# A change to a kernel

A Trainium2 kernel in raw Bass. Each change is traced through the code before it is run; then its result is given, and at the end why.

## The kernel

This version passes the check below. Parts that the changes do not touch are left out, as marked.

~~~python
import concourse.bass as bass
from concourse import mybir
from contextlib import ExitStack
F32 = mybir.dt.float32
F16 = mybir.dt.float16
I32 = mybir.dt.int32
U32 = mybir.dt.uint32
ALU = mybir.AluOpType
ACT = mybir.ActivationFunctionType
AX = mybir.AxisListType.X
P = 128
TAPS = 9
OFFS = 27
OPAD = 32
RB = 4
TILE = 128
MACRO = 4
MPX = TILE * MACRO
CORNERS = 4
PAIR = 2
SLOTS = 3
GN_EPS = 1e-5
BN_EPS = 1e-5
WRANGE = 64.0
GROUP = 8
class Shapes:
    def __init__(self, x):
        self.B, self.C, self.H, self.W = x.shape
        self.KC = self.C // P
        self.HW = self.H * self.W
        self.NB = self.H // RB
        self.BPX = RB * self.W
        self.BT = self.BPX // TILE
        self.NT = self.B * self.HW // TILE
        self.NM = self.NT // MACRO
        self.TH, self.TW = self.H + 1, self.W + 1
# ... lines 37 to 43 stand in the diff
    def __call__(self, instruction):
        self.at += 1
        instruction.then_inc(self.sem, 1)
        self.eng.wait_ge(self.sem, self.at)
class Tools:
    def __init__(self, nc, sh, keep):
        self.nc, self.sh, self.keep = nc, sh, keep
    def sem(self, name):
        return self.keep.enter_context(self.nc.semaphore(name))
    def sb(self, name, shape, dt, stack=None):
        return (stack or self.keep).enter_context(self.nc.sbuf_tensor(name, shape, dt))
    def ps(self, name, shape, dt, stack):
        return stack.enter_context(self.nc.psum_tensor(name, shape, dt))
def open_count(t, K, eng, sem):
    i, K.opened = K.opened, K.opened + 1
    eng.dma_start(K.opening[0:1, i * P:(i + 1) * P], K.dram["ident"][0:1, :]).then_inc(sem, 16)
def newton_rsqrt(dve, link, v, root, out, tmp):
    link(dve.reciprocal(out, root))
    link(dve.tensor_tensor(tmp, out, out, ALU.mult))
    link(dve.tensor_tensor(tmp, tmp, v, ALU.mult))
    link(dve.tensor_scalar(tmp, tmp, -0.5, 1.5, ALU.mult, ALU.add))
    link(dve.tensor_tensor(out, out, tmp, ALU.mult))
def phase_constants(t, K, dram):
    nc, sh = t.nc, t.sh
    loaded, zero_ready, zeroed = t.sem("const_loaded"), t.sem("zero_ready"), t.sem("border_zeroed")
    rows = sh.TH
    with ExitStack() as st:
        zeros = t.sb("zeros", [P, 2 * sh.C], F32, st)
        block = st.enter_context(nc.Block())
        @block.vector
        def _(dve):
            dve.memset(zeros[:, :], 0.0).then_inc(zero_ready, 1)
        @block.sync
        def _(sp):
            n = 0
            for dst, src in ((K.ident, dram["ident"]), (K.gmat, dram["gmat"]), (K.fold, dram["fold"])):
                sp.dma_start(dst[:, :], src).then_inc(loaded, 16)
                n += 16
            sp.wait_ge(zero_ready, 1)
            z = 0
            for b in range(sh.B):
                tab = dram["table"][b * sh.TH * sh.TW:(b + 1) * sh.TH * sh.TW, :].rearrange(
                    "(y x) (s c) -> y x s c", x=sh.TW, c=sh.C)
                for slot, (dy, dx) in enumerate(((0, 0), (1, 0), (0, 1), (1, 1))):
                    sp.dma_start(tab[dy * sh.H, :, slot, :], zeros[0:sh.TW, 0:sh.C]).then_inc(zeroed, 16)
                    sp.dma_start(tab[1 - dy:1 - dy + sh.H, dx * sh.W, slot, :],
                                 zeros[0:sh.H, 0:sh.C]).then_inc(zeroed, 16)
                    z += 32
            sp.wait_ge(loaded, n)
            sp.wait_ge(zeroed, z)
    assert rows <= P
def phase_input_stats(t, K, x):
    nc, sh = t.nc, t.sh
# ... lines 97 to 99 left out
    with ExitStack() as st:
        xin = [t.sb(f"stat_in{i}", [P, sh.CH], F32, st) for i in range(2)]
        block = st.enter_context(nc.Block())
        @block.sync
        def _(sp):
            with sp.Fori(0, sh.B * sh.KC) as bk:
                for c in range(sh.NCH):
                    sp.wait_ge(used, bk * sh.NCH + (c + 1))
                    sp.dma_start(xin[c % 2][:, :], src[bk, :, c * sh.CH:(c + 1) * sh.CH])\
                        .then_inc(loaded[c % 2], 16)
        @block.vector
        def _(dve):
            dve.sem_inc(used, 2)
            with dve.Fori(0, sh.B * sh.KC) as bk:
                for c in range(sh.NCH):
                    dve.wait_ge(loaded[c % 2], bk * (8 * sh.NCH) + 16 * (c // 2 + 1))
                    for j in range(sh.CH // 512):
                        i = dve.bn_stats(K.xstats[:, bk, c * (sh.CH // 512) + j, :],
                                         xin[c % 2][:, j * 512:(j + 1) * 512])
                    i.then_inc(used, 1)
def phase_group_norm(t, K, tag):
    nc, sh = t.nc, t.sh
    n = sh.B * sh.KC
    dve_step = t.sem(f"gn_step{tag}")
# ... lines 124 to 126 left out
    with ExitStack() as st:
# ... lines 128 to 136 left out
        block = st.enter_context(nc.Block())
        @block.vector
        def _(dve):
            link = Link(dve, dve_step)
            for i in range(n):
                link(dve.bn_aggr(mv[:, i, :], K.xstats[:, i, :, :].rearrange("p a b -> p (a b)")))
            dve.tensor_copy(mean[:, :], mv[:, :, 0]).then_inc(mean_ready, 1)
            dve.wait_ge(mean_summed, 1)
            link(dve.tensor_copy(gmean[:, :], ps_mean[:, 0:n]))
            link(dve.tensor_tensor(dev[:, :], mean[:, :], gmean[:, :], ALU.subtract))
            link(dve.tensor_tensor(dev[:, :], dev[:, :], dev[:, :], ALU.mult))
            dve.tensor_tensor(dev[:, :], dev[:, :], mv[:, :, 1], ALU.add).then_inc(var_ready, 1)
            dve.wait_ge(var_summed, 1)
            dve.tensor_scalar(var[:, :], ps_var[:, 0:n], GN_EPS, None, ALU.add).then_inc(root_asked, 1)
            dve.wait_ge(root_done, 1)
            newton_rsqrt(dve, link, var[:, :], root[:, :], K.gscale[:, :], tmp[:, :])
            link(dve.tensor_tensor(tmp[:, :], gmean[:, :], K.gscale[:, :], ALU.mult))
            dve.tensor_scalar(K.gshift[:, :], tmp[:, :], -1.0, None, ALU.mult)
        @block.tensor
        def _(pe):
            pe.wait_ge(mean_ready, 1)
            pe.matmul(ps_mean[:, 0:n], K.gmat[:, :], mean[:, :], start=True, stop=True).then_inc(mean_summed, 1)
            pe.wait_ge(var_ready, 1)
            pe.matmul(ps_var[:, 0:n], K.gmat[:, :], dev[:, :], start=True, stop=True).then_inc(var_summed, 1)
        @block.scalar
        def _(act):
            act.wait_ge(root_asked, 1)
            act.activation(root[:, :], var[:, :], ACT.Sqrt).then_inc(root_done, 1)
def phase_weights(t, K, w, tag):
    nc, sh = t.nc, t.sh
    nd, no = sh.KC * TAPS * sh.C, sh.KC * TAPS * OFFS
    wd_loaded, wo_loaded, small_loaded = (t.sem(f"{n}_loaded{tag}") for n in ("wd", "wo", "small"))
    dve_step = t.sem(f"w_step{tag}")
    max_ready, max_done = t.sem(f"w_max_ready{tag}"), t.sem(f"w_max_done{tag}")
    with ExitStack() as st:
# ... lines 172 to 176 left out
        block = st.enter_context(nc.Block())
        wo3 = wo[:, :].rearrange("p (a o) -> p a o", o=OFFS)
        @block.sync
        def _(sp):
            sp.dma_start(wd[:, :].rearrange("p (k n) -> p k n", k=sh.KC),
                         w["w_dcn"].rearrange("(k p) t o -> p k (t o)", p=P)).then_inc(wd_loaded, 16)
            sp.dma_start(wo[:, :].rearrange("p (k n) -> p k n", k=sh.KC),
                         w["w_off"].rearrange("(k p) t o -> p k (t o)", p=P)).then_inc(wo_loaded, 16)
            for j in range(sh.BT):
                sp.dma_start(K.boff[:, j, :], w["b_off"].rearrange("(a n) -> a n", a=1)
                             .to_broadcast([P, OFFS])).then_inc(small_loaded, 16)
            for i, name in enumerate(K.vec_names):
                sp.dma_start(K.vecs[:, i, :], w[name]).then_inc(small_loaded, 16)
            sp.wait_ge(small_loaded, 16 * (sh.BT + len(K.vec_names)))
        @block.vector
        def _(dve):
            link = Link(dve, dve_step)
# ... lines 194 to 199 left out
            dve.wait_ge(max_done, 1)
            link(dve.tensor_scalar(K.unscale[:, :], gmax[:, :], 1e-30, 1.0 / WRANGE, ALU.max, ALU.mult))
            link(dve.reciprocal(inv[:, :], K.unscale[:, :]))
            link(dve.tensor_scalar(K.woh[:, :, 0:OFFS], wo3, inv[:, 1:2], None, ALU.mult))
            dve.scalar_tensor_tensor(K.wol[:, :, 0:OFFS], wo3, inv[:, 1:2], K.woh[:, :, 0:OFFS],
                                     ALU.mult, ALU.subtract)
            link(dve.tensor_scalar(K.wdh[:, :], wd[:, :], inv[:, 0:1], None, ALU.mult))
            dve.scalar_tensor_tensor(K.wdl[:, :], wd[:, :], inv[:, 0:1], K.wdh[:, :], ALU.mult, ALU.subtract)
        @block.gpsimd
        def _(pool):
            pool.wait_ge(max_ready, 2)
            pool.partition_all_reduce(gmax[:, :], amax[:, :], P, bass.bass_isa.ReduceOp.max).then_inc(max_done, 1)
def phase_prepare(t, K, x, table, tag):
# ... lines 213 to 222 stand in the diff
    conv_done = t.sem(f"off_conv{tag}")
# ... lines 224 to 229 stand in the diff
    with ExitStack() as st:
        raw = [t.sb(f"raw{i}{tag}", [P, KC, HR, W], F32, st) for i in range(2)]
        xn = [t.sb(f"xn{i}{tag}", [P, KC, HR, W], F32, st) for i in range(2)]
        xh = [t.sb(f"xh{i}{tag}", [P, KC, HR, W + 2], F16, st) for i in range(2)]
# ... lines 234 to 258 stand in the diff
            act.sem_inc(om_copied, 2)
            def copy_offsets(n, par):
# ... lines 261 to 269 stand in the diff
                    i = act.activation(xn[par][:, k, lo:hi, :], raw[par][:, k, lo:hi, :], ACT.Identity,
                                       bias=K.gshift[:, bass.ds(b * KC + k, 1)],
                                       scale=K.gscale[:, bass.ds(b * KC + k, 1)])
# ... lines 273 to 278 stand in the diff
                if not top:
# ... lines 280 to 311 stand in the diff
                                          xh[par][:, k, lo:hi, 1:W + 1], ALU.subtract)
                i.then_inc(low_done, 1)
                dve.wait_ge(turned, n + 3)
                dve.wait_ge(written[par], n * 32 + (16 - 32 * par))
# ... lines 316 to 324 stand in the diff
        def _(pe):
            pe.sem_inc(turned, 2)
            pe.sem_inc(conv_done, 2)
            pe.sem_inc(om_turned, 2)
            pe.wait_ge(pads, 1)
            def turn_offsets(n, par):
                pe.wait_ge(om_copied, n + 3)
                pe.wait_ge(om_done, n + 1)
                for j in range(sh.BT):
# ... lines 334 to 350 stand in the diff
                        g = q % 4
                        ky, kx = tap // 3, tap % 3
                        i = pe.matmul(ps_om[par][g * OPAD:(g + 1) * OPAD, 0:sh.BPX],
                                      wt[:, k * TAPS + tap, :],
                                      xt[par][:, k, ky:ky + RB, kx:kx + W],
                                      start=(pas == 0 and q < 4), stop=(pas == 2 and q >= len(terms) - 4))
                i.then_inc(conv_done, 1)
                if bottom:
                    turn_offsets(n, par)
            blocks(pe, turn_and_convolve)
        @block.sync
# ... lines 362 to 368 stand in the diff
                                 .rearrange("r x c -> x r c"), stage[par][:, :, :]).then_inc(written[par], 16)
# ... lines 370 to 421 stand in the diff
    SPI = 2 * TAPS
    gathered = [[t.sem(f"gathered{i}_{j}{tag}") for j in range(MACRO // PAIR)] for i in range(SLOTS)]
    idx_ready = t.sem(f"idx_ready{tag}")
    corner0 = t.sem(f"corner0{tag}")
    mixed = t.sem(f"mixed{tag}")
    sampled = t.sem(f"sampled{tag}")
    turned = t.sem(f"s_turned{tag}")
    high_done = t.sem(f"s_high{tag}")
    low_done = t.sem(f"s_low{tag}")
    convolved = t.sem(f"convolved{tag}")
    evacuated = t.sem(f"evacuated{tag}")
    finished = t.sem(f"finished{tag}")
    stored = [t.sem(f"stored{i}{tag}") for i in range(2)]
    res_loaded = [t.sem(f"res_loaded{i}{tag}") for i in range(2)] if residual is not None else None
    MPI = sh.HW // MPX
    def by_pixel(a):
        return a.rearrange("b (k p) h w -> b p k (h w)", p=P)
    with ExitStack() as st:
        G = [t.sb(f"G{i}{tag}", [P, MACRO, CORNERS * C], F32, st) for i in range(SLOTS)]
        acc = [t.sb(f"acc{i}{tag}", [P, MACRO, C], F32, st) for i in range(2)]
        sh_ = [t.sb(f"samp_h{i}{tag}", [P, KC, MPX], F16, st) for i in range(2)]
        sl_ = [t.sb(f"samp_l{i}{tag}", [P, KC, MPX], F16, st) for i in range(2)]
        outs = [t.sb(f"outs{i}{tag}", [P, KC, MPX], F32, st) for i in range(2)]
        idxs = [t.sb(f"idxs{i}{tag}", [P, MACRO, TAPS], U32, st) for i in range(2)]
        res = [t.sb(f"res{i}{tag}", [P, KC, MPX], F32, st) for i in range(2)] if residual is not None else None
        ps_t = [t.ps(f"ps_t{i}{tag}", [P, KC, MPX], F32, st) for i in range(2)]
        ps_o = [t.ps(f"ps_o{i}{tag}", [P, KC, MPX], F32, st) for i in range(2)]
        block = st.enter_context(nc.Block())
        @block.gpsimd
        def _(pool):
            with pool.Fori(0, sh.NM // 2) as it:
                for s in range(SPI):
                    n, mp, tap, slot = it * SPI + s, s // TAPS, s % TAPS, s % SLOTS
                    if tap == 0:
                        pool.wait_ge(idx_ready, it * 2 + (mp + 1))
                    for j in range(MACRO):
                        if j % PAIR == 0:
                            pool.wait_ge(sampled, n * MACRO + (j + PAIR))
                            pool.nop(nofuse=True)
                        pool.indirect_dma_start(
                            G[slot][:, j, :], None, table,
                            bass.IndirectOffsetOnAxis(idxs[mp][:, j, tap:tap + 1], 0))\
                            .then_inc(gathered[slot][j // PAIR], 16)
        def weight(it, s, j, corner):
            tile = it * (2 * MACRO) + (s // TAPS * MACRO + j)
            return K.wts[:, bass.ds(tile, 1), s % TAPS, corner]
        @block.scalar
        def _(act):
            act.sem_inc(evacuated, 2)
            def high(it, s):
                n, par = it * SPI + s, s % 2
                act.wait_ge(turned, n + 3)
                act.wait_ge(convolved, n + 1)
                act.activation(sh_[par][:, :, :], ps_t[par][:, :, :], ACT.Copy).then_inc(high_done, 1)
            def evacuate(it, mp):
                m = it * 2 + mp
                act.wait_ge(convolved, it * SPI + (mp + 1) * TAPS + 2)
# ... lines 479 to 488 left out
            with act.Fori(0, sh.NM // 2) as it:
                for s in range(SPI):
                    n, slot, par = it * SPI + s, s % SLOTS, s % 2
                    act.wait_ge(turned, n + 1)
# ... lines 493 to 506 left out
        def _(dve):
            dve.sem_inc(sampled, SLOTS * MACRO)
            dve.sem_inc(low_done, 2)
            dve.sem_inc(finished, 2)
            def stage_rows(tile, mp):
                dve.tensor_copy(idxs[mp][:, :, :], K.idx[:, tile, :]).then_inc(idx_ready, 1)
            def low(it, s):
                n, par = it * SPI + s, s % 2
                dve.wait_ge(high_done, n + 1)
                dve.tensor_tensor(sl_[par][:, :, :], ps_t[par][:, :, :], sh_[par][:, :, :], ALU.subtract)\
                    .then_inc(low_done, 1)
# ... lines 518 to 528 left out
            with dve.Fori(0, sh.NM // 2) as it:
                for s in range(SPI):
                    n, slot, par = it * SPI + s, s % SLOTS, s % 2
                    if s % TAPS == 0:
                        dve.wait_ge(sampled, (n + SLOTS) * MACRO)
                        stage_rows(bass.ds(it * (2 * MACRO) + (s // TAPS + 1) * MACRO, MACRO),
                                   (s // TAPS + 1) % 2)
                    for pair in range(MACRO // PAIR):
                        for corner in range(1, CORNERS):
                            for half in range(PAIR):
                                j = pair * PAIR + half
                                if corner == 1:
                                    dve.wait_ge(corner0, n * MACRO + j + 1)
                                else:
                                    dve.wait_ge(mixed, (n * (MACRO // PAIR) + pair) * (2 * PAIR)
                                                + ((corner - 2) * PAIR + half + 1))
                                dve.scalar_tensor_tensor(
                                    acc[par][:, j, :], G[slot][:, j, corner * C:(corner + 1) * C],
                                    weight(it, s, j, corner), acc[par][:, j, :], ALU.mult, ALU.add)\
                                    .then_inc(sampled if corner == CORNERS - 1 else mixed, 1)
# ... lines 549 to 555 left out
        def _(pe):
            pe.sem_inc(turned, 2)
            pe.sem_inc(convolved, 2)
            def turn(it, s):
                n, par = it * SPI + s, s % 2
                pe.wait_ge(sampled, (n + 1 + SLOTS) * MACRO)
                pe.wait_ge(low_done, n + 1)
# ... lines 563 to 566 left out
                i.then_inc(turned, 1)
            def convolve(it, s):
                n, par, mp, tap = it * SPI + s, s % 2, s // TAPS, s % TAPS
                pe.wait_ge(low_done, n + 3)
                if tap == 0:
                    pe.wait_ge(evacuated, it * 2 + (mp + 1))
                for o in range(KC):
                    for k in range(KC):
                        at = (k * TAPS + tap) * C + o * P
# ... lines 576 to 587 left out
        def _(sp):
            for mp in range(2):
                open_count(t, K, sp, stored[mp])
            with sp.Fori(0, sh.B) as b:
                with sp.Fori(0, MPI // 2) as q:
                    for mp in range(2) if residual is not None else ():
                        sp.wait_ge(finished, b * MPI + q * 2 + (mp + 1))
# ... lines 595 to 597 left out
                    for mp in range(2):
                        sp.wait_ge(evacuated if residual is None else finished, b * MPI + q * 2 + (mp + 3))
                        sp.dma_start(by_pixel(dst)[b, :, :, bass.ds(q * (2 * MPX) + mp * MPX, MPX)],
                                     outs[mp][:, :, :]).then_inc(stored[mp], 16)
            for mp in range(2):
                sp.wait_ge(stored[mp], 16 * (sh.NM // 2) + 16)
def phase_out_scale(t, K, running, tag):
    nc, sh = t.nc, t.sh
    v = {name: K.vecs[:, i, :] for i, name in enumerate(K.vec_names)}
    un = K.unscale[:, 0:1]
    dve_step = t.sem(f"os_step{tag}")
    root_asked, root_done = t.sem(f"os_root_asked{tag}"), t.sem(f"os_root_done{tag}")
    with ExitStack() as st:
# ... lines 611 to 614 left out
        block = st.enter_context(nc.Block())
        @block.vector
        def _(dve):
            link = Link(dve, dve_step)
            if not running:
                link(dve.memset(tmp[:, :], 1.0))
                dve.tensor_scalar(K.oscale[:, :], tmp[:, :], un, None, ALU.mult)
                dve.tensor_copy(K.oshift[:, :], v["b_dcn"])
                return
            dve.tensor_scalar(var[:, :], v["bn_var"], BN_EPS, None, ALU.add).then_inc(root_asked, 1)
            dve.wait_ge(root_done, 1)
            newton_rsqrt(dve, link, var[:, :], root[:, :], inv[:, :], tmp[:, :])
            link(dve.tensor_tensor(inv[:, :], inv[:, :], v["gamma"], ALU.mult))
            dve.tensor_scalar(K.oscale[:, :], inv[:, :], un, None, ALU.mult)
            link(dve.tensor_tensor(tmp[:, :], v["b_dcn"], v["bn_mean"], ALU.subtract))
            link(dve.tensor_tensor(tmp[:, :], tmp[:, :], inv[:, :], ALU.mult))
            dve.tensor_tensor(K.oshift[:, :], tmp[:, :], v["beta"], ALU.add)
        @block.scalar
        def _(act):
            if running:
                act.wait_ge(root_asked, 1)
                act.activation(root[:, :], var[:, :], ACT.Sqrt).then_inc(root_done, 1)
def phase_batch_norm(t, K, tag):
    nc, sh = t.nc, t.sh
    v = {name: K.vecs[:, i, :] for i, name in enumerate(K.vec_names)}
    dve_step = t.sem(f"bn_step{tag}")
    root_asked, root_done = t.sem(f"bn_root_asked{tag}"), t.sem(f"bn_root_done{tag}")
    with ExitStack() as st:
# ... lines 643 to 646 left out
        block = st.enter_context(nc.Block())
        @block.vector
        def _(dve):
            link = Link(dve, dve_step)
            for k in range(sh.KC):
                link(dve.bn_aggr(mv[:, k, :], K.ystats[:, k, :, :].rearrange("p a b -> p (a b)")))
            dve.tensor_scalar(var[:, :], mv[:, :, 1], BN_EPS, None, ALU.add).then_inc(root_asked, 1)
            dve.wait_ge(root_done, 1)
            newton_rsqrt(dve, link, var[:, :], root[:, :], K.bscale[:, :], tmp[:, :])
            link(dve.tensor_tensor(K.bscale[:, :], K.bscale[:, :], v["gamma"], ALU.mult))
            link(dve.tensor_tensor(tmp[:, :], mv[:, :, 0], K.bscale[:, :], ALU.mult))
            dve.tensor_tensor(K.bshift[:, :], v["beta"], tmp[:, :], ALU.subtract)
        @block.scalar
        def _(act):
            act.wait_ge(root_asked, 1)
            act.activation(root[:, :], var[:, :], ACT.Sqrt).then_inc(root_done, 1)
def phase_residual(t, K, x, y, dst, tag):
    nc, sh = t.nc, t.sh
    loaded = [t.sem(f"r_loaded{i}{tag}") for i in range(2)]
    relued = t.sem(f"r_relued{tag}")
    done = t.sem(f"r_done{tag}")
    stored = [t.sem(f"r_stored{i}{tag}") for i in range(2)]
    view = {n: a.rearrange("b (k p) h w -> b k p (h w)", p=P) for n, a in (("x", x), ("y", y), ("d", dst))}
    per = sh.KC * sh.NCH
    with ExitStack() as st:
# ... lines 672 to 674 left out
        block = st.enter_context(nc.Block())
        @block.sync
        def _(sp):
            with sp.Fori(0, sh.B) as b:
                for k in range(sh.KC):
                    for c in range(sh.NCH):
                        i, px = c % 2, slice(c * sh.CH, (c + 1) * sh.CH)
                        sp.wait_ge(done, b * per + (k * sh.NCH + c + 1))
                        sp.dma_start(yb[i][:, :], view["y"][b, k, :, px]).then_inc(loaded[i], 16)
                        sp.dma_start(xb[i][:, :], view["x"][b, k, :, px]).then_inc(loaded[i], 16)
        @block.scalar
        def _(act):
            with act.Fori(0, sh.B) as b:
                for k in range(sh.KC):
                    for c in range(sh.NCH):
                        i = c % 2
                        act.wait_ge(loaded[i], b * (per * 16) + (k * sh.NCH + c - i) * 16 + 32)
                        act.activation(yb[i][:, :], yb[i][:, :], ACT.Relu, bias=K.bshift[:, k:k + 1],
                                       scale=K.bscale[:, k:k + 1]).then_inc(relued, 1)
        @block.vector
        def _(dve):
            dve.sem_inc(done, 2)
            with dve.Fori(0, sh.B) as b:
                for k in range(sh.KC):
                    for c in range(sh.NCH):
                        i, n = c % 2, b * per + k * sh.NCH + c
                        dve.wait_ge(relued, n + 1)
                        dve.wait_ge(stored[i], b * (per * 8) + ((k * sh.NCH + c - i) * 8 + 16))
                        dve.tensor_tensor(ob[i][:, :], yb[i][:, :], xb[i][:, :], ALU.add).then_inc(done, 1)
                        dve.wait_ge(done, n + 3)
                        for j in range(sh.CH // 512):
                            q = dve.bn_stats(K.xstats[:, bass.ds(b * sh.KC + k, 1), c * (sh.CH // 512) + j, :],
                                             ob[i][:, j * 512:(j + 1) * 512])
                        q.then_inc(K.counted, 1)
        @block.gpsimd
        def _(pool):
            for i in range(2):
                open_count(t, K, pool, stored[i])
            with pool.Fori(0, sh.B) as b:
                for k in range(sh.KC):
                    for c in range(sh.NCH):
                        i, n, px = c % 2, b * per + k * sh.NCH + c, slice(c * sh.CH, (c + 1) * sh.CH)
                        pool.wait_ge(K.counted, n + 1)
                        pool.dma_start(view["d"][b, k, :, px], ob[i][:, :]).then_inc(stored[i], 16)
            for i in range(2):
                pool.wait_ge(stored[i], 8 * sh.B * per + 16)
class Kept:
    pass
def deformable_net(nc, x, layers, consts, out):
    sh = Shapes(x)
    KC, C = sh.KC, sh.C
    with ExitStack() as keep:
        t = Tools(nc, sh, keep)
        K = Kept()
        K.ident = t.sb("ident", [P, P], F32)
        K.gmat = t.sb("gmat", [P, P], F32)
        K.fold = t.sb("fold", [P, OPAD], F32)
        K.xstats = t.sb("xstats", [P, sh.B * KC, sh.HW // 512, 6], F32)
        K.ystats = t.sb("ystats", [P, KC, sh.NM, 6], F32)
        K.gscale = t.sb("gscale", [P, sh.B * KC], F32)
        K.gshift = t.sb("gshift", [P, sh.B * KC], F32)
        K.oscale = t.sb("oscale", [P, KC], F32)
        K.oshift = t.sb("oshift", [P, KC], F32)
        K.bscale = t.sb("bscale", [P, KC], F32)
        K.bshift = t.sb("bshift", [P, KC], F32)
        K.unscale = t.sb("unscale", [P, 2], F32)
        K.vecs = t.sb("vecs", [P, 5, KC], F32)
        K.boff = t.sb("boff", [P, sh.BT, OFFS], F32)
        K.wdh = t.sb("wdh", [P, KC * TAPS * C], F16)
# ... lines 744 to 750 stand in the diff
        K.counted = t.sem("counted")
        table = nc.dram_tensor("table", [sh.B * sh.TH * sh.TW, CORNERS * C], F32).ap()
        y = nc.dram_tensor("conv_out", [sh.B, C, sh.H, sh.W], F32).ap()
        x1 = nc.dram_tensor("layer_out", [sh.B, C, sh.H, sh.W], F32).ap()
        dram = dict(consts, table=table)
        K.dram = dram
        phase_constants(t, K, dram)
        phase_input_stats(t, K, x)
        for layer, w in enumerate(layers):
            tag = f"_{layer}"
            src = x if layer == 0 else x1
            running = "bn_var" in w
            K.vec_names = [n for n in ("b_dcn", "gamma", "beta", "bn_mean", "bn_var") if n in w]
            phase_group_norm(t, K, tag)
# ... lines 765 to 771 stand in the diff
                phase_sample(t, K, table, y, None, tag)
                phase_batch_norm(t, K, tag)
                phase_residual(t, K, src, y, x1, tag)
def kernel(**inputs):
    import numpy as np
    import concourse.bacc as bacc
    from concourse.bass_utils import run_bass_kernel_spmd
    x = np.ascontiguousarray(inputs["x"])
    B, C, H, W = x.shape
    arrays = {"x": x}
    for layer in range(2):
        pre = f"L{layer}_conv_"
        for name in ("w_off", "b_off", "w_dcn", "b_dcn", "gamma", "beta") + (("bn_mean", "bn_var") if layer else ()):
            a = np.asarray(inputs[pre + name])
            if name.startswith("w_"):
                a = a.reshape(a.shape[0], C, TAPS).transpose(1, 2, 0)
            elif name != "b_off":
                a = a.reshape(C // P, P).T
            arrays[f"l{layer}_{name}"] = np.ascontiguousarray(a)
# ... lines 791 to 798 stand in the diff
    arrays["fold"] = (chan[:, None] % OPAD == np.arange(OPAD)[None, :]).astype(np.float32)
    nc = bacc.Bacc("TRN2", target_bir_lowering=False, num_devices=1)
    aps = {name: nc.dram_tensor(f"in_{name}", a.shape, mybir.dt.from_np(a.dtype), kind="ExternalInput").ap()
# ... lines 802 to 808 stand in the diff
~~~

## The check

Each version is built for the chip and then run in the instruction-level simulator with its race detector on. The run must end, and the outputs must be finite and agree with the reference within bounds. A version can fail by a data race, a semaphore race, a deadlock, NaN or inf, wrong values, a read of memory that it has not written, or a refusal by the build. The simulator fills memory that was never written with NaN and refuses most reads of bytes that still belong to an earlier tile.

## Change 1, to the kernel above

~~~diff
--- before.py
+++ after.py
@@ -37,7 +37,7 @@
         self.CH = 1536 if self.HW % 3072 == 0 else 512
         self.NCH = self.HW // self.CH
         assert self.NB % 2 == 0 and self.NM % 2 == 0 and self.NCH % 2 == 0
-        assert self.HW % MPX == 0 and self.BPX % TILE == 0 and self.W + 2 <= P
+        assert self.H == self.W and self.HW % MPX == 0 and self.BPX % TILE == 0 and self.W + 2 <= P
 class Link:
     def __init__(self, eng, sem):
         self.eng, self.sem, self.at = eng, sem, 0
@@ -213,10 +213,14 @@
     nc, sh = t.nc, t.sh
     NB, W, KC = sh.NB, sh.W, sh.KC
     HR = RB + 2
+    PT = 2 * sh.BT
+    CHAIN = 10
     raw_loaded = [t.sem(f"raw_loaded{i}{tag}") for i in range(2)]
     normed = t.sem(f"normed{tag}")
     high_done = t.sem(f"high_done{tag}")
     low_done = t.sem(f"low_done{tag}")
+    row_carried = t.sem(f"row_carried{tag}")
+    halo_carried = t.sem(f"halo_carried{tag}")
     turned = t.sem(f"turned{tag}")
     staged = t.sem(f"staged{tag}")
     written = [t.sem(f"tab_written{i}{tag}") for i in range(2)]
@@ -224,6 +228,9 @@
     om_copied = t.sem(f"om_copied{tag}")
     om_turned = t.sem(f"om_turned{tag}")
     om_done = t.sem(f"om_done{tag}")
+    mask_done = t.sem(f"mask_done{tag}")
+    coords = t.sem(f"coords{tag}")
+    base_loaded = t.sem(f"base_loaded{tag}")
     pads = t.sem(f"pads{tag}")
     xsrc = x.rearrange("b (k p) h w -> b p k (h w)", p=P)
     tab = table.rearrange("(b y x) (s c) -> b y x s c", y=sh.TH, x=sh.TW, c=sh.C)
@@ -234,25 +241,59 @@
         xl = [t.sb(f"xl{i}{tag}", [P, KC, HR, W + 2], F16, st) for i in range(2)]
         stage = [t.sb(f"stage{i}{tag}", [W, RB, sh.C], F32, st) for i in range(2)]
         om_sb = [t.sb(f"om_sb{i}{tag}", [P, sh.BPX], F32, st) for i in range(2)]
+        base = t.sb(f"base{tag}", [P, sh.NT, 2 * TAPS], F32, st)
+        row_base = t.sb(f"row_base{tag}", [P, sh.NT, TAPS], F32, st)
+        om = t.sb(f"om{tag}", [P, PT, OFFS], F32, st)
+        mask = t.sb(f"mask{tag}", [P, PT, TAPS], F32, st)
+        pos = t.sb(f"pos{tag}", [P, PT, 2 * TAPS], F32, st)
+        whole = t.sb(f"whole{tag}", [P, PT, 2 * TAPS], I32, st)
+        up = t.sb(f"up{tag}", [P, PT, 2 * TAPS], F32, st)
+        low = t.sb(f"low{tag}", [P, PT, 2 * TAPS], F32, st)
+        above = t.sb(f"above{tag}", [P, PT, 2 * TAPS], F32, st)
+        below = t.sb(f"below{tag}", [P, PT, 2 * TAPS], F32, st)
+        above_m = t.sb(f"above_m{tag}", [P, PT, TAPS], F32, st)
+        below_m = t.sb(f"below_m{tag}", [P, PT, TAPS], F32, st)
+        row = t.sb(f"row{tag}", [P, PT, TAPS], F32, st)
         ps_x = [t.ps(f"ps_x{i}{tag}", [P, RB * sh.C], F32, st) for i in range(2)]
         ps_om = [t.ps(f"ps_om{i}{tag}", [P, 512], F32, st) for i in range(2)]
         ps_ot = [t.ps(f"ps_ot{i}{tag}", [P, 512], F32, st) for i in range(2)]
         block = st.enter_context(nc.Block())
         def blocks(eng, body):
             with eng.Fori(0, sh.B) as b:
-                body(b * NB, b, 0, 0, 1, HR, True, False)
+                body(b * NB, b, 0, 0, 1, HR, True, False, None)
                 with eng.Fori(0, NB // 2 - 1) as q:
-                    for e in (1, 2):
-                        body(b * NB + q * 2 + e, b, q * 2 + e, e % 2, 0, HR, False, False)
-                body(b * NB + (NB - 1), b, NB - 1, 1, 0, HR - 1, False, True)
+                    body(b * NB + q * 2 + 1, b, q * 2 + 1, 1, 2, HR, False, False, None)
+                    body(b * NB + q * 2 + 2, b, q * 2 + 2, 0, 2, HR, False, False, b * (NB // 2) + q)
+                body(b * NB + (NB - 1), b, NB - 1, 1, 2, HR - 1, False, True, b * (NB // 2) + (NB // 2 - 1))
         @block.gpsimd
         def _(pool):
-            def load(n, b, r, par, lo, hi, top, bottom):
+            pool.sem_inc(row_carried, 2)
+            pool.sem_inc(halo_carried, 2)
+            def load_and_carry(n, b, r, par, lo, hi, top, bottom, pair):
                 pool.wait_ge(normed, n + 1)
                 pool.dma_start(raw[par][:, :, lo:hi, :].rearrange("p k r w -> p k (r w)"),
                                xsrc[b, :, :, bass.ds(r * (RB * W) + (lo - 1) * W, (hi - lo) * W)])\
                     .then_inc(raw_loaded[par], 16)
-            blocks(pool, load)
+                pool.wait_ge(turned, n + 1)
+                pool.wait_ge(low_done, n + 1)
+                pool.wait_ge(conv_done, n + 1)
+                if top:
+                    pool.sem_inc(row_carried, 1)
+                    pool.memset(xh[par][:, :, 0:1, :], 0.0)
+                    pool.memset(xl[par][:, :, 0:1, :], 0.0).then_inc(halo_carried, 1)
+                    return
+                pool.wait_ge(normed, n + 2)
+                pool.nop(nofuse=True)
+                pool.tensor_copy(xn[par][:, :, 1:2, :], xn[1 - par][:, :, HR - 1:HR, :]).then_inc(row_carried, 1)
+                if bottom:
+                    pool.memset(xh[par][:, :, HR - 1:HR, :], 0.0)
+                    pool.memset(xl[par][:, :, HR - 1:HR, :], 0.0)
+                pool.wait_ge(low_done, n + 2)
+                pool.nop(nofuse=True)
+                pool.tensor_copy(xh[par][:, :, 0:2, :], xh[1 - par][:, :, HR - 2:HR, :])
+                pool.tensor_copy(xl[par][:, :, 0:2, :], xl[1 - par][:, :, HR - 2:HR, :]).then_inc(halo_carried, 1)
+            pool.wait_ge(pads, 1)
+            blocks(pool, load_and_carry)
         @block.scalar
         def _(act):
             act.sem_inc(normed, 2)
@@ -261,9 +302,10 @@
                 act.wait_ge(conv_done, n + 3)
                 act.wait_ge(om_turned, n + 1)
                 act.activation(om_sb[par][:, :], ps_om[par][:, 0:sh.BPX], ACT.Copy).then_inc(om_copied, 1)
-            def norm(n, b, r, par, lo, hi, top, bottom):
+            def norm(n, b, r, par, lo, hi, top, bottom, pair):
                 act.wait_ge(raw_loaded[par], n * 8 + (16 - 8 * par))
                 act.wait_ge(turned, n + 1)
+                act.wait_ge(row_carried, n + 2)
                 act.wait_ge(low_done, n + 1)
                 act.nop(nofuse=True)
                 for k in range(KC):
@@ -273,6 +315,7 @@
                 i.then_inc(normed, 1)
                 act.wait_ge(normed, n + 3)
                 act.wait_ge(conv_done, n + 1)
+                act.wait_ge(halo_carried, n + 2)
                 for k in range(KC):
                     i = act.activation(xh[par][:, k, lo:hi, 1:W + 1], xn[par][:, k, lo:hi, :], ACT.Copy)
                 i.then_inc(high_done, 1)
@@ -280,32 +323,61 @@
                     copy_offsets(n - 1, 1 - par)
                 if bottom:
                     copy_offsets(n, par)
+                if pair is not None:
+                    act.wait_ge(om_done, n + (3 if bottom else 2))
+                    act.wait_ge(coords, (pair + 1) * CHAIN)
+                    act.activation(mask[:, :, :], om[:, :, 2 * TAPS:3 * TAPS], ACT.Sigmoid).then_inc(mask_done, 1)
             blocks(act, norm)
         @block.vector
         def _(dve):
             dve.sem_inc(low_done, 2)
             dve.sem_inc(staged, 2)
             dve.sem_inc(om_done, 2)
+            dve.sem_inc(coords, CHAIN)
             for par in range(2):
                 for buf in (xh[par], xl[par]):
                     dve.memset(buf[:, :, :, 0:1], 0.0)
                     i = dve.memset(buf[:, :, :, W + 1:W + 2], 0.0)
             i.then_inc(pads, 1)
-            dve.wait_ge(pads, 1)
-            def store_offsets(n, b, r, par):
+            dve.memset(K.idx[:, sh.NT:sh.NT + MACRO, :], 0)
+            dve.wait_ge(base_loaded, 32)
+            def store_offsets(n, par):
                 dve.wait_ge(om_turned, n + 3)
                 dve.scalar_tensor_tensor(
-                    K.om[:, bass.ds(b * (sh.HW // TILE) + r * sh.BT, sh.BT), :],
+                    om[:, par * sh.BT:(par + 1) * sh.BT, :],
                     ps_ot[par][:, 0:sh.BT * OPAD].rearrange("p (t o) -> p t o", o=OPAD)[:, :, 0:OFFS],
                     K.unscale[:, 1:2], K.boff[:, :, :], ALU.mult, ALU.add).then_inc(om_done, 1)
-            def split_and_stage(n, b, r, par, lo, hi, top, bottom):
+            def coordinates(n, pair):
+                done = [0]
+                def link(instruction):
+                    done[0] += 1
+                    instruction.then_inc(coords, 1)
+                    dve.wait_ge(coords, pair * CHAIN + (CHAIN + done[0]))
+                tiles = bass.ds(pair * PT, PT)
+                ys, xs = slice(0, 2 * TAPS, 2), slice(1, 2 * TAPS, 2)
+                dve.wait_ge(om_done, n + 3)
+                link(dve.tensor_tensor(pos[:, :, :], om[:, :, 0:2 * TAPS], base[:, tiles, :], ALU.add))
+                link(dve.tensor_scalar(pos[:, :, :], pos[:, :, :], -1.0, float(sh.H), ALU.max, ALU.min))
+                link(dve.tensor_copy(whole[:, :, :], pos[:, :, :]))
+                link(dve.tensor_tensor(up[:, :, :], whole[:, :, :], pos[:, :, :], ALU.is_gt))
+                link(dve.tensor_tensor(low[:, :, :], whole[:, :, :], up[:, :, :], ALU.subtract))
+                link(dve.tensor_scalar(low[:, :, :], low[:, :, :], float(sh.H - 1), None, ALU.min))
+                link(dve.tensor_tensor(above[:, :, :], pos[:, :, :], low[:, :, :], ALU.subtract))
+                dve.scalar_tensor_tensor(row[:, :, :], low[:, :, ys], float(sh.TW), low[:, :, xs],
+                                         ALU.mult, ALU.add)
+                link(dve.tensor_scalar(below[:, :, :], above[:, :, :], -1.0, 1.0, ALU.mult, ALU.add))
+                dve.tensor_tensor(K.idx[:, tiles, :], row[:, :, :], row_base[:, tiles, :], ALU.add)
+                dve.wait_ge(mask_done, pair + 1)
+                dve.tensor_tensor(below_m[:, :, :], below[:, :, ys], mask[:, :, :], ALU.mult)
+                link(dve.tensor_tensor(above_m[:, :, :], above[:, :, ys], mask[:, :, :], ALU.mult))
+                for corner, (wy, wx) in enumerate(((below_m, below), (above_m, below), (below_m, above),
+                                                   (above_m, above))):
+                    i = dve.tensor_tensor(K.wts[:, tiles, :, corner], wy[:, :, :], wx[:, :, xs], ALU.mult)
+                link(i)
+                assert done[0] == CHAIN
+            def split_and_stage(n, b, r, par, lo, hi, top, bottom, pair):
                 dve.wait_ge(conv_done, n + 1)
-                if top:
-                    dve.memset(xh[par][:, :, 0:1, :], 0.0)
-                    dve.memset(xl[par][:, :, 0:1, :], 0.0)
-                if bottom:
-                    dve.memset(xh[par][:, :, HR - 1:HR, :], 0.0)
-                    dve.memset(xl[par][:, :, HR - 1:HR, :], 0.0)
+                dve.wait_ge(halo_carried, n + 2)
                 dve.wait_ge(high_done, n + 1)
                 for k in range(KC):
                     i = dve.tensor_tensor(xl[par][:, k, lo:hi, 1:W + 1], xn[par][:, k, lo:hi, :],
@@ -316,9 +388,11 @@
                 dve.tensor_copy(stage[par][:, :, :].rearrange("w r c -> w (r c)"), ps_x[par][0:W, :])\
                     .then_inc(staged, 1)
                 if not top:
-                    store_offsets(n - 1, b, r - 1, 1 - par)
+                    store_offsets(n - 1, 1 - par)
                 if bottom:
-                    store_offsets(n, b, r, par)
+                    store_offsets(n, par)
+                if pair is not None:
+                    coordinates(n if bottom else n - 1, pair)
             blocks(dve, split_and_stage)
         terms = [(k, tap) for k in range(KC) for tap in range(TAPS)]
         @block.tensor
@@ -334,17 +408,19 @@
                     i = pe.matmul(ps_ot[par][:, j * OPAD:(j + 1) * OPAD], om_sb[par][:, j * TILE:(j + 1) * TILE],
                                   K.fold[:, :], start=True, stop=True)
                 i.then_inc(om_turned, 1)
-            def turn_and_convolve(n, b, r, par, lo, hi, top, bottom):
+            def turn_and_convolve(n, b, r, par, lo, hi, top, bottom, pair):
                 pe.wait_ge(normed, n + 3)
+                pe.wait_ge(row_carried, n + 3)
                 pe.wait_ge(staged, n + 1)
-                for row in range(RB):
+                for row_ in range(RB):
                     for k in range(KC):
-                        at = row * sh.C + k * P
-                        i = pe.transpose(ps_x[par][0:W, at:at + P], xn[par][:, k, 1 + row, :], K.ident[:, :])
+                        at = row_ * sh.C + k * P
+                        i = pe.transpose(ps_x[par][0:W, at:at + P], xn[par][:, k, 1 + row_, :], K.ident[:, :])
                 i.then_inc(turned, 1)
                 if not top:
                     turn_offsets(n - 1, 1 - par)
                 pe.wait_ge(low_done, n + 3)
+                pe.wait_ge(halo_carried, n + 3)
                 pe.wait_ge(om_copied, n + 1)
                 for pas, (wt, xt) in enumerate(((K.woh, xh), (K.wol, xh), (K.woh, xl))):
                     for q, (k, tap) in enumerate(terms):
@@ -362,7 +438,9 @@
         def _(sp):
             for par in range(2):
                 open_count(t, K, sp, written[par])
-            def write(n, b, r, par, lo, hi, top, bottom):
+            for dst, name in ((base, "base"), (row_base, "row_base")):
+                sp.dma_start(dst[:, :, :].rearrange("p t k -> p (t k)"), K.dram[name]).then_inc(base_loaded, 16)
+            def write(n, b, r, par, lo, hi, top, bottom, pair):
                 sp.wait_ge(staged, n + 3)
                 for slot, (dy, dx) in enumerate(((0, 0), (1, 0), (0, 1), (1, 1))):
                     sp.dma_start(tab[b, bass.ds(r * RB + (1 - dy), RB), 1 - dx:1 - dx + W, slot, :]
@@ -370,52 +448,6 @@
             blocks(sp, write)
             for par in range(2):
                 sp.wait_ge(written[par], 32 * sh.B * NB + 16)
-def phase_coordinates(t, K, dram, tag):
-    nc, sh = t.nc, t.sh
-    base_loaded = t.sem(f"base_loaded{tag}")
-    mask_done = t.sem(f"mask_done{tag}")
-    dve_step = t.sem(f"co_step{tag}")
-    with ExitStack() as st:
-        def plane(name, dt=F32):
-            return t.sb(name + tag, [P, sh.NT, TAPS], dt, st)[:, :, :]
-        base = {c: plane(f"base_{c}") for c in "yx"}
-        low = {c: plane(f"low_{c}") for c in "yx"}
-        above = {c: plane(f"above_{c}") for c in "yx"}
-        below = {c: plane(f"below_{c}") for c in "yx"}
-        whole, mask = plane("whole", I32), plane("mask")
-        block = st.enter_context(nc.Block())
-        @block.sync
-        def _(sp):
-            for c in "yx":
-                sp.dma_start(base[c].rearrange("p t k -> p (t k)"), dram["base_" + c]).then_inc(base_loaded, 16)
-        @block.scalar
-        def _(act):
-            act.activation(mask, K.om[:, :, 18:27], ACT.Sigmoid).then_inc(mask_done, 1)
-        @block.vector
-        def _(dve):
-            link = Link(dve, dve_step)
-            dve.wait_ge(base_loaded, 32)
-            for c, size, first in (("y", sh.H, 0), ("x", sh.W, 1)):
-                link(dve.tensor_tensor(above[c], K.om[:, :, first:18:2], base[c], ALU.add))
-                link(dve.tensor_scalar(above[c], above[c], -1.0, float(size), ALU.max, ALU.min))
-                link(dve.tensor_copy(whole, above[c]))
-                link(dve.tensor_copy(low[c], whole))
-                link(dve.tensor_tensor(below[c], low[c], above[c], ALU.is_gt))
-                link(dve.tensor_tensor(low[c], low[c], below[c], ALU.subtract))
-                link(dve.tensor_scalar(low[c], low[c], float(size - 1), None, ALU.min))
-                link(dve.tensor_tensor(above[c], above[c], low[c], ALU.subtract))
-                link(dve.tensor_scalar(below[c], above[c], -1.0, 1.0, ALU.mult, ALU.add))
-            dve.wait_ge(mask_done, 1)
-            link(dve.tensor_tensor(below["y"], below["y"], mask, ALU.mult))
-            link(dve.tensor_tensor(above["y"], above["y"], mask, ALU.mult))
-            for corner, (wy, wx) in enumerate(((below, below), (above, below), (below, above), (above, above))):
-                dve.tensor_tensor(K.wts[:, :, :, corner], wy["y"], wx["x"], ALU.mult)
-            link(dve.scalar_tensor_tensor(low["y"], low["y"], float(sh.TW), low["x"], ALU.mult, ALU.add))
-            per = sh.NT // sh.B
-            for b in range(sh.B):
-                dve.tensor_scalar(K.idx[:, b * per:(b + 1) * per, :], low["y"][:, b * per:(b + 1) * per, :],
-                                  float(b * sh.TH * sh.TW + sh.TW + 1), None, ALU.add)
-            dve.memset(K.idx[:, sh.NT:sh.NT + MACRO, :], 0)
 def phase_sample(t, K, table, dst, residual, tag):
     nc, sh = t.nc, t.sh
     KC, C = sh.KC, sh.C
@@ -744,7 +776,6 @@
         K.wdl = t.sb("wdl", [P, KC * TAPS * C], F16)
         K.woh = t.sb("woh", [P, KC * TAPS, OPAD], F16)
         K.wol = t.sb("wol", [P, KC * TAPS, OPAD], F16)
-        K.om = t.sb("om", [P, sh.NT, OFFS], F32)
         K.wts = t.sb("wts", [P, sh.NT, TAPS, CORNERS], F32)
         K.idx = t.sb("idx", [P, sh.NT + MACRO, TAPS], U32)
         K.opening, K.opened = t.sb("opening", [1, 10 * P], F32), 0
@@ -765,7 +796,6 @@
             phase_weights(t, K, w, tag)
             phase_out_scale(t, K, running, tag)
             phase_prepare(t, K, src, table, tag)
-            phase_coordinates(t, K, dram, tag)
             if running:
                 phase_sample(t, K, table, out, src, tag)
             else:
@@ -791,8 +821,10 @@
     NT = B * H * W // TILE
     lane, tile, tap = np.arange(P)[:, None, None], np.arange(NT)[None, :, None], np.arange(TAPS)[None, None, :]
     pixel = (tile * TILE + lane) % (H * W)
-    arrays["base_y"] = (pixel // W - 1 + tap // 3).astype(np.float32).reshape(P, NT * TAPS)
-    arrays["base_x"] = (pixel % W - 1 + tap % 3).astype(np.float32).reshape(P, NT * TAPS)
+    where = np.stack([pixel // W - 1 + tap // 3, pixel % W - 1 + tap % 3], axis=-1)
+    arrays["base"] = where.astype(np.float32).reshape(P, NT * TAPS * 2)
+    first = tile * TILE // (H * W) * ((H + 1) * (W + 1)) + (W + 1) + 1
+    arrays["row_base"] = np.broadcast_to(first, (P, NT, TAPS)).astype(np.float32).reshape(P, NT * TAPS)
     chan = np.arange(P)
     arrays["ident"] = np.eye(P, dtype=np.float32)
     arrays["gmat"] = ((chan[:, None] // GROUP == chan[None, :] // GROUP) / np.float32(GROUP)).astype(np.float32)
@@ -802,7 +834,7 @@
            for name, a in arrays.items()}
     out = nc.dram_tensor("out", x.shape, F32, kind="ExternalOutput").ap()
     layers = [{name[3:]: ap for name, ap in aps.items() if name.startswith(f"l{layer}_")} for layer in range(2)]
-    consts = {name: aps[name] for name in ("base_y", "base_x", "ident", "gmat", "fold")}
+    consts = {name: aps[name] for name in ("base", "row_base", "ident", "gmat", "fold")}
     deformable_net(nc, aps["x"], layers, consts, out)
     r = run_bass_kernel_spmd(nc, [{f"in_{name}": a for name, a in arrays.items()}], core_ids=[0])
     return r.results[0]["out"]
~~~

### Trace

1. Hunks in order.
 - `Shapes` asserts `self.H == self.W`.
 - `phase_prepare` gains `PT`, `CHAIN` and the semaphores `row_carried`, `halo_carried`, `mask_done`, `coords`, `base_loaded`.
 - It gains SBUF tiles `base`, `row_base`, `om`, `mask`, `pos`, `whole`, `up`, `low`, `above`, `below`, `above_m`, `below_m`, `row`. PSUM tiles stay.
 - `blocks` passes `lo=2` to every block but the first of an image, plus a `pair` index.
 - Pool now loads, carries halo rows between `xn`, `xh`, `xl` parities, and zeroes the borders.
 - ACT adds two carry waits and a sigmoid per pair.
 - DVE adds `coordinates` and loses the border memsets and its `pads` wait.
 - PE adds two carry waits. SP loads `base` and `row_base`.
 - `phase_coordinates`, its call and `K.om` go. The host arrays are merged.

2. Row geometry. Index i of block r is image row 4r-1+i, with HR = 6. With `lo=2` the load starts at 4r+1, which is index 2. `xn[par]` row 1 takes `xn[1-par]` row 5, image row 4(r-1)-1+5 = 4r: correct. `xh` and `xl` rows 0:2 take rows 4:6, images 4r-1 and 4r: correct. Row 0 of `xn` is never written for any block, but PE reads `1 + row_`, rows 1 to 4, and ACT and DVE read `lo:hi`. No unwritten row is read.

3. Are the pad columns present in the copied rows? `pool.wait_ge(pads, 1)` precedes `blocks`, and the carry copies full width W+2. ACT and DVE write only columns 1:W+1. The removed DVE wait served memsets that now live behind Pool's wait.

4. Carry counts. Both semaphores start at 2. ACT at block n waits `row_carried` n+2, intended as carries 0 to n-1, so row 5 of `xn[par]` (block n-2) has been read by carry n-1 before ACT overwrites it. PE waits n+3, intended as carry n. The `halo_carried` waits of ACT, DVE (n+2) and PE (n+3) follow the same arithmetic. Pool's `turned`, `low_done` and `conv_done` n+1 free block n-2's buffers; `normed` n+2 and `low_done` n+2 mean block n-1 is produced. The counts are right provided each increment stands for its own carry.

5. Deadlock at the first trips. n=0: all Pool waits are met by the initial 2; the top branch increments both. ACT needs `row_carried` 2 and proceeds. n=1: Pool needs `normed` 3, given by ACT block 0, then `low_done` 3 from DVE block 0, which needs `high_done` 1 and `halo_carried` 2. No cycle. n=2 (pair 0): ACT copies offsets of block 1, then waits `om_done` 4; DVE block 2 stores block 1, raising it to 4, after `high_done` 3 that ACT has already sent. At the bottom, ACT runs `copy_offsets(n)` before waiting n+3, PE turns it, and DVE stores it. That too ends.

6. `coordinates`. Links: two for `pos`, `whole`, `up`, two for `low`, `above`, `below`, `above_m`, final corner: ten, equal to CHAIN. Pair 0 waits 11 to 20 over an initial 10; ACT's `(pair + 1) * CHAIN` = 10 for pair 0 and 20 for pair 1, so `mask` is not overwritten while pair 0 reads it. `om` halves: block 2q goes to half 0, 2q+1 to half 1, and the next store into half 0 follows DVE's own wait on `mask_done`, so the sigmoid has read it. `row` and `below_m` are unlinked, but a later instruction on the strict FIFO DVE queue is waited for before their readers.

7. Values. `where` interleaves y and x, matching `om` 0:18 and slices `ys`, `xs`. Clamp -1 to H serves both axes through the new assert. `low` lies in -1 to H-1; `row` plus `row_base` equals the old index with its image offset. Tiles `pair*PT`: pair b·NB/2+q starts at block 2q. `K.idx` tail memset is kept. Writing U32 from F32 is the same conversion as before.

8. Legality and space. Pool's new operands are SBUF only. Sigmoid reads SBUF. `K.om` of NT·108 bytes leaves, and `base` plus `row_base` of the same NT·108 bytes live only in this phase, so the lasting total falls. PT tiles are small.

9. Is Pool's bottom `memset` of `xh[par]` row 5 ordered after carry n-1, which read that row? Both are Pool instructions on the same partitions, and the Trainium skill's GPSIMD page says each Q7 core handles its own 16 partitions and moves on after finishing its share. Same-partition order holds per core, so this write after a read closes.

10. What does each `row_carried` increment prove? Non-top blocks attach it to the copy: `pool.tensor_copy(xn[par][:, :, 1:2, :], ...).then_inc(row_carried, 1)`. Top blocks use a bare `pool.sem_inc(row_carried, 1)`. For image 0 nothing precedes it. For image 1, n = NB, the preceding Pool work includes the row copy of block NB-1. The Trainium skill's PSUM page says semaphore operations run on the sequencer, which only waits for earlier instructions to be dispatched, so such an increment is not a completion signal.

11. Does any wait between order them? After the NB-1 row copy Pool waits `low_done` NB+1 (block NB-2), then at n = NB `normed`, `turned`, `low_done`, `conv_done` NB+1, all again block NB-2. None depends on carry NB-1, and no wait on `row_carried` stands on Pool. So the bare increment may arrive before the copy's. With carries 0 to NB-2 done the count is NB+1; the bare increment makes NB+2.

12. Who accepts NB+2? PE in block NB-1 waits `row_carried` (NB-1)+3 = NB+2 and would transpose `xn[1]` row 1 before the carry lands. ACT in block NB waits NB+2 and would overwrite `xn[0]` row 5 while it is still being read. Both waits can be met by a different increment. The long convolution before `conv_done` makes the bad timing unlikely, but it is not an order. `halo_carried` avoids this, since its top increment sits on a Pool memset.

13. The fault needs a second image; the batch is not printed, though `sh.B` loops and per-image `row_base` suggest more than one. It also needs the detector to treat `sem_inc` as unordered with Pool's earlier copy, which the printed lines do not settle. No other place failed. The forecast is a semaphore race on `row_carried`, with a pass as the alternative if the increment is taken in Pool's order.

Verdict before the run: it fails with a semaphore race (chance of passing: 45 in 100).

### Result

The version failed with a data race.

~~~text
RaceCondition: Single-core race (core 0)
WRITE(xh1_0) without proper synchronization with prior op READ(xh1_0) which is Pool instruction #96, but this WRITE is only synchronized with Pool instructions through #93.
Prior Instruction I-530 :  PL TensorCopy out=[dt.float16@xh0_0_set:[[1176, 128], [588, 2], [1, 196]]] in=[dt.float16@xh1_0_set+392:[[1176, 128], [588, 2], [1, 196]]] 
Current Instruction I-550 :  PL Memset out=[dt.float16@xh1_0_set+490:[[1176, 128], [588, 2], [1, 98]]] mode=Const constant=0 
~~~

## Trying a fix

I-550 is the bottom `pool.memset(xh[par][:, :, HR - 1:HR, :], 0.0)`: offset 490 is 5 rows of 98, so row 5 of `xh[1]`. I-530, Pool #96, is the previous block's carry into `xh[0]`, reading rows 4 and 5 of `xh[1]` from offset 392. The added bottom memset overwrites row 5 in block n, but Pool's waits cover Pool only through #93. Its `conv_done` n+1 covers block n-2, and `low_done` n+2 comes after the memset. Step 9 named this pair and wrongly took queue order for enough. The `xl` memset has the same gap. Pool must wait for carry n-1, meaning `halo_carried` n+2. Placing this before `if top:` also orders the bare `row_carried` increment after the previous row copy.

~~~diff
--- before.py
+++ after.py
@@ -278,4 +278,5 @@
                 pool.wait_ge(low_done, n + 1)
                 pool.wait_ge(conv_done, n + 1)
+                pool.wait_ge(halo_carried, n + 2)
                 if top:
                     pool.sem_inc(row_carried, 1)
~~~

The initial 2 plus carries 0 to n-1 make exactly n+2. The last of those increments sits on the `xl` copy, which follows both the `xh` copy and the row copy on Pool, so both border memsets become ordered. Every later increment of `halo_carried` follows this wait on Pool, and the awaited copies are already issued, so no cycle or false count arises. The remaining risk is a fault in a later block or in `coordinates` that this stop hid. Chance of passing: 80 in 100.

The patched version passed the check.

The pass confirms that waiting for the previous carry orders the border memsets; the patched version was not run on a chip. The patch cures the fault. It gives up possible overlap between Pool carries in blocks that clear no border. The run does not show the bare increment of `row_carried` failing without the wait. The forecast's "sits on the `xl` copy" is false after a top block, whose increment sits on the `xl` memset.

## Why change 1 failed

The rule comes from the message: the checker does not let Pool's issue order alone order two Pool instructions on the same bytes where one of them writes; a semaphore wait or an explicit drain must prove the earlier one finished. Before the change, DVE cleared the borders and no carry read them, so its `conv_done` wait for PE, with its `pads` wait before the blocks, was enough.

On a chip this pair looks harmless. Both operands are whole 128-partition tiles, so the same core serves each partition, and the GPSIMD page says a core starts the next instruction after its share of the last. Not run.

The trace in hindsight. Step 9 went wrong. It closed the pair with "Same-partition order holds per core, so this write after a read closes." That argues about the chip; it assumed the race detector credits the same per-core order. The printed code gave reason to doubt it: `Link` makes DVE wait on its own semaphore after an instruction, while in the failing version no Pool wait names `halo_carried`. Counting as step 11 did for `row_carried` would have shown carry n-1 unproved. Step 4 has the same gap: `turned`, `low_done` and `conv_done` n+1 do not free all of block n-2's buffers, because carry n-1 also reads rows 4 and 5 of its `xh` and `xl`. For the same reason "No other place failed" in step 13 is false.

Steps 10 to 12 named a second fault, the bare `pool.sem_inc(row_carried, 1)`. Its arithmetic holds for PE: every earlier Pool wait reaches only block NB-2. The ACT half of step 12 is false: in the bottom block NB-1, ACT's `copy_offsets(n, par)` waits for `conv_done` NB+2, which PE sends only after `halo_carried` NB+2, so carry NB-1 is done before ACT's block NB writes `xn[0]`. No run shows it as a failure. The patched version does not have it: at n = NB the new wait demands carry NB-1 before the bare increment.

To carry over. When a change moves buffer carries and border clears onto Pool, check for each Pool write that a semaphore wait or an explicit drain proves every earlier Pool access to those bytes finished; for this checker, issue order on Pool, even on the same partitions, does not close it.
